# A change to a kernel

A Trainium2 kernel in Tile for eight cores. Each change is traced through the code before it is run; then its result is given, and at the end why.

## The reference

~~~python
import numpy as np
import jax
import jax.numpy as jnp
def _softmax(x, axis=-1):
    return jax.nn.softmax(x, axis=axis)
def _gelu(x):
    return jax.nn.gelu(x, approximate=True)
def _silu(x):
    return jax.nn.silu(x)
def _sigmoid(x):
    return jax.nn.sigmoid(x)
def _layernorm(x, axis=-1, eps=1e-05):
    m = jnp.mean(x, axis=axis, keepdims=True)
    v = jnp.var(x, axis=axis, keepdims=True)
    return (x - m) / jnp.sqrt(v + eps)
def _scatter_add(tgt, idx, src, axis=0):
    return tgt.at[idx].add(src)
def _segment_sum(src, seg, n):
    return jax.ops.segment_sum(src, seg, n)
kernel_name = 'mk_sandwich_d1_jaxref_r8_a41854'
def setup_float32(seed: int=0):
    np.random.seed(seed)
    _w = jnp.asarray
    def _L0_attn_setup():
        import jax, jax.numpy as jnp
        import numpy as np
        from jax import lax
        D_MODEL = 128
        STATE_DIM = 64
        BATCH = 4
        SEQ_LEN = 1024
        def _cayley_eigenvalues(a_params, n):
            half = n // 2
            a_full = jnp.zeros((n,), dtype=a_params.dtype)
            a_full = a_full.at[1:half + 1].set(a_params)
            a_full = a_full.at[half + 1:].set(-a_params[::-1][:n - half - 1])
            a_hat = jnp.fft.fft(a_full)
            omega = jnp.imag(a_hat)
            ones = jnp.ones_like(omega)
            num = lax.complex(ones, -omega)
            den = lax.complex(ones, omega)
            return num / den
        key = jax.random.key(0)
        k1, k2, k3, k4 = jax.random.split(key, 4)
        u = jax.random.normal(k1, (BATCH, SEQ_LEN, D_MODEL), dtype=jnp.float32)
        a_params = jax.random.normal(k2, (STATE_DIM // 2,), dtype=jnp.float32) * 0.1
        B_w = jax.random.normal(k3, (STATE_DIM, D_MODEL), dtype=jnp.float32) / np.sqrt(D_MODEL)
        C_w = jax.random.normal(k4, (D_MODEL, STATE_DIM), dtype=jnp.float32) / np.sqrt(STATE_DIM)
        D = jnp.ones((D_MODEL,), dtype=jnp.float32)
        return {'u': u, 'a_params': a_params, 'B_w': B_w, 'C_w': C_w, 'D': D}
    _L0_attn_in = _L0_attn_setup()
    def _L0_ffn_setup():
        import jax, jax.numpy as jnp
        import numpy as np
        B, S, H = (2, 128, 128)
        E, F = (8, 512)
        GATE_TEMP = 0.1
        key = jax.random.key(0)
        ks = jax.random.split(key, 6)
        s_h = 1.0 / np.sqrt(H)
        s_f = 1.0 / np.sqrt(F)
        return {'hidden_states': jax.random.normal(ks[0], (B, S, H), dtype=jnp.float32), 'w_router': jax.random.normal(ks[1], (H, E), dtype=jnp.float32) * s_h, 'w_gating': jax.random.normal(ks[2], (H, E), dtype=jnp.float32) * s_h, 'w_gate': jax.random.normal(ks[3], (E, H, F), dtype=jnp.float32) * s_h, 'w_up': jax.random.normal(ks[4], (E, H, F), dtype=jnp.float32) * s_h, 'w_down': jax.random.normal(ks[5], (E, F, H), dtype=jnp.float32) * s_f}
    _L0_ffn_in = _L0_ffn_setup()
    _d = {'L0_attn_u': _L0_attn_in['u'], 'L0_attn_a_params': _L0_attn_in['a_params'], 'L0_attn_B_w': _L0_attn_in['B_w'], 'L0_attn_C_w': _L0_attn_in['C_w'], 'L0_attn_D': _L0_attn_in['D'], 'L0_ffn_w_router': _L0_ffn_in['w_router'], 'L0_ffn_w_gating': _L0_ffn_in['w_gating'], 'L0_ffn_w_gate': _L0_ffn_in['w_gate'], 'L0_ffn_w_up': _L0_ffn_in['w_up'], 'L0_ffn_w_down': _L0_ffn_in['w_down']}
    _x0 = _d['L0_attn_u']
    _d['L0_attn_u'] = jax.random.normal(jax.random.fold_in(jax.random.key(0), 1), (16, 512, 128), dtype=_x0.dtype)
    del _x0
    return _d
def reference_float32(L0_attn_u, L0_attn_a_params, L0_attn_B_w, L0_attn_C_w, L0_attn_D, L0_ffn_w_router, L0_ffn_w_gating, L0_ffn_w_gate, L0_ffn_w_up, L0_ffn_w_down):
    def _L0_attn_ref(u, a_params, B_w, C_w, D):
        import jax, jax.numpy as jnp
        import numpy as np
        from jax import lax
        D_MODEL = 128
        STATE_DIM = 64
        BATCH = 4
        SEQ_LEN = 1024
        def _cayley_eigenvalues(a_params, n):
            half = n // 2
            a_full = jnp.zeros((n,), dtype=a_params.dtype)
            a_full = a_full.at[1:half + 1].set(a_params)
            a_full = a_full.at[half + 1:].set(-a_params[::-1][:n - half - 1])
            a_hat = jnp.fft.fft(a_full)
            omega = jnp.imag(a_hat)
            ones = jnp.ones_like(omega)
            num = lax.complex(ones, -omega)
            den = lax.complex(ones, omega)
            return num / den
        batch, seq_len, d = u.shape
        n = B_w.shape[0]
        Bu = jnp.einsum('btd,nd->btn', u, B_w)
        eig = _cayley_eigenvalues(a_params, n)
        t = jnp.arange(seq_len, dtype=jnp.float32)
        kernel = jnp.exp(t[:, None] * jnp.log(eig)[None, :])
        fft_len = 1
        while fft_len < 2 * seq_len:
            fft_len *= 2
        pad = fft_len - seq_len
        kernel_padded = jnp.pad(kernel, ((0, pad), (0, 0)))
        K_hat = jnp.fft.fft(kernel_padded, axis=0)
        Bu_padded = jnp.pad(Bu, ((0, 0), (0, pad), (0, 0))).astype(jnp.complex64)
        Bu_hat = jnp.fft.fft(Bu_padded, axis=1)
        h = jnp.fft.ifft(K_hat[None] * Bu_hat, axis=1).real[:, :seq_len, :]
        y = jnp.einsum('btn,dn->btd', h, C_w) + D * u
        return y
    def _L0_ffn_ref(hidden_states, w_router, w_gating, w_gate, w_up, w_down):
        import jax, jax.numpy as jnp
        import numpy as np
        B, S, H = (2, 128, 128)
        E, F = (8, 512)
        GATE_TEMP = 0.1
        x = hidden_states
        router_probs = jax.nn.softmax(jnp.einsum('bsh,he->bse', x, w_router), axis=-1)
        gate_weights = jax.nn.softmax(jnp.einsum('bsh,he->bse', x, w_gating) / GATE_TEMP, axis=-1)
        g = jnp.einsum('bsh,ehf->ebsf', x, w_gate)
        u = jnp.einsum('bsh,ehf->ebsf', x, w_up)
        h = jax.nn.silu(g) * u
        expert_out = jnp.einsum('ebsf,efh->ebsh', h, w_down)
        cw = router_probs * gate_weights
        cw = cw / (jnp.sum(cw, axis=-1, keepdims=True) + 1e-09)
        out = jnp.einsum('ebsh,bse->bsh', expert_out, cw)
        return out
    x = L0_attn_u
    x = x + _layernorm(_L0_attn_ref(_layernorm(x, axis=-1), L0_attn_a_params, L0_attn_B_w, L0_attn_C_w, L0_attn_D), axis=-1)
    x = x + _layernorm(_L0_ffn_ref(_layernorm(x, axis=-1), L0_ffn_w_router, L0_ffn_w_gating, L0_ffn_w_gate, L0_ffn_w_up, L0_ffn_w_down), axis=-1)
    return x
_drawn_inputs = setup_float32
def setup_float32(seed=0):
    import zlib
    import numpy as np
    out = dict(_drawn_inputs(seed))
    spreads = {'L0_attn_D': (1.0, 0.2)}
    factors = {}
    for name, (base, spread) in spreads.items():
        noise = np.random.default_rng([zlib.crc32(name.encode()), seed]).standard_normal(out[name].shape)
        drawn = base * np.exp(spread * noise) if base else spread * noise
        out[name] = jnp.asarray(drawn.astype(out[name].dtype))
    for name, factor in factors.items():
        out[name] = (out[name] * factor).astype(out[name].dtype)
    return out
def setup_inputs():
    return {k: jnp.asarray(v).astype(jnp.bfloat16) for k, v in setup_float32(0).items()}
def reference(**inputs):
    out = reference_float32(**{k: v.astype(jnp.float32) for k, v in inputs.items()})
    return jax.tree.map(lambda v: v.astype(jnp.bfloat16), out)
~~~

## The kernel

This version passes the check below. Parts that the changes do not touch are left out, as marked.

~~~python
import numpy as np
import ml_dtypes
import concourse.bass as bass
import concourse.tile as tile
from concourse import mybir
from concourse.kernels.custom_comms.operand import get_peer_info
from concourse.libnrt import ArmIdentity
F32 = mybir.dt.float32
BF16 = mybir.dt.bfloat16
ACTF = mybir.ActivationFunctionType
OP = mybir.AluOpType
AX = mybir.AxisListType
ET = mybir.EngineType
P = 128
NSEQ = 2
NJ = 4
T = 512
D = 128
NS = 64
NH = 32
E = 8
F = 512
NC4 = 4
EPS = 1e-5
C_SM, C_FP, C_ID, C_CE, C_PM, C_ON = 0, 64, 128, 256, 384, 512
C_W = 640
def input_shard_spec():
    return {"L0_attn_u": (("core_a", "core_b", "hbm"), None, None)}
# ... lines 29 to 70 left out
def kernel(tc: tile.TileContext, ins: dict, outs: list) -> None:
# ... lines 72 to 86 left out
    cw_scr = [nc.dram_tensor(f"cw_scr{s}", [E, T], BF16) for s in range(NSEQ)]
    blocks = [(0, 0, 4), (1, 0, 2), (1, 2, 1), (1, 3, 1)]
    from contextlib import ExitStack
    with ExitStack() as ctx:
        cpool = ctx.enter_context(tc.tile_pool(name="const", bufs=1))
        spool = ctx.enter_context(tc.tile_pool(name="seq", bufs=2))
        small = ctx.enter_context(tc.tile_pool(name="small", bufs=4))
        hpool = ctx.enter_context(tc.tile_pool(name="hid", bufs=12))
        xwpool = ctx.enter_context(tc.tile_pool(name="xw", bufs=10))
        pps = ctx.enter_context(tc.tile_pool(name="pps", bufs=2, space=bass.MemoryType.PSUM))
        gps = ctx.enter_context(tc.tile_pool(name="gps", bufs=2, space=bass.MemoryType.PSUM))
        ups = ctx.enter_context(tc.tile_pool(name="ups", bufs=2, space=bass.MemoryType.PSUM))
        ops_ = ctx.enter_context(tc.tile_pool(name="ops", bufs=1, space=bass.MemoryType.PSUM))
        every = [cpool.tile([P, 8, nj * D], BF16, name=f"every{k}") for k, (_, _, nj) in enumerate(blocks)]
# ... lines 101 to 108 left out
        x_t = [spool.tile([P, NJ, D], BF16, name="x_t") for _ in range(NSEQ)]
        ca = cpool.tile([P, C_W], BF16, name="ca")
        a3 = cpool.tile([97, 1], BF16, name="a3")
        b_nat = cpool.tile([NS, D], BF16, name="b_nat")
        c_nat = cpool.tile([P, NS], BF16, name="c_nat")
        d_col = cpool.tile([P, 1], BF16, name="d_col")
        wr = cpool.tile([P, 2, E], BF16, name="wr")
        tri_t = cpool.tile([P, 896], BF16, name="tri_t")
        warm = cpool.tile([P, 256], BF16, name="warm")
# ... lines 118 to 124 left out
        nc.sync.dma_start(out=c_nat[:], in_=c_in[:, :])
        nc.gpsimd.dma_start(out=d_col[:], in_=d_in[:].unsqueeze(1))
        nc.gpsimd.dma_start(out=tri_t[:], in_=tri_d[:, :])
        nc.sync.dma_start(out=x_t[1][:], in_=u_in[1].rearrange("(p j) d -> p j d", j=NJ))
        nc.sync.dma_start(out=wr[:, 0, :], in_=wr_in[:, :])
        nc.sync.dma_start(out=wr[:, 1, :], in_=wgt_in[:, :])
        wg = cpool.tile([P, E, F], BF16, name="wg")
        wu = cpool.tile([P, E, F], BF16, name="wu")
        wd = cpool.tile([P, E, NC4, D], BF16, name="wd")
# ... lines 134 to 144 left out
        tjs = cf[:, 0:4]
        nhalf = cf[:, 4:8]
        halfpi = cf[:, 8:9]
        eps_t = cf[:, 9:10]
        EPSB = eps_t
        def tri(j):
            return tri_t[:, (3 - j) * 128 : (3 - j) * 128 + 512]
        wt = ops_.tile([P, 256], F32, name="wt", tag="o1")
        def dummies(n):
            for _ in range(n):
                nc.tensor.matmul(wt[:], lhsT=warm[:, 0:128], rhs=warm[:], start=True, stop=True)
        xT, r1, ag1 = [None] * 2, [None] * 2, [None] * 2
        for s in range(NSEQ):
            r1[s] = small.tile([P, NJ], F32, name="r1")
            ag1[s] = small.tile([P, NJ, 2], F32, name="ag1")
        ve1 = [small.tile([P, NJ], F32, name="ve1") for _ in range(NSEQ)]
        def bn(s, j):
            st = small.tile([P, 6], F32, name="st1", bufs=8)
            nc.vector.bn_stats(out=st[:], in_=x_t[s][:, j])
            return st
        def ag(s, j, st):
            nc.vector.bn_aggr(out=ag1[s][:, j], in_=st[:])
        def r1_pow(s, js):
            sl = slice(js[0], js[-1] + 1)
            nc.gpsimd.tensor_scalar(out=ve1[s][:, sl], in0=ag1[s][:, sl, 1], scalar1=1.0, scalar2=EPS, op0=OP.mult, op1=OP.add)
            nc.gpsimd.tensor_tensor(out=r1[s][:, sl], in0=ve1[s][:, sl], in1=nhalf[:, sl], op=OP.pow)
        def transpose4(src, pool, tag):
            tp = pool.tile([P, T], BF16, name="tp", tag=tag)
            for j in range(NJ):
                nc.tensor.transpose(tp[:, j * P : (j + 1) * P], src(j), ident)
            return tp
        def x_trans(s):
            return transpose4(lambda j: x_t[s][:, j], pps, "pp")
        def x_copy(s, tp):
            xT[s] = spool.tile([P, T], BF16, name="xT")
            nc.scalar.copy(out=xT[s][:], in_=tp[:])
        dummies(10)
        setp = ups.tile([P, 4, P], F32, name="setp", tag="u")
        om = setp[:, 0, 0 : 2 * NH]
        nc.tensor.matmul(om, lhsT=a3[:].broadcast_to([97, P]), rhs=smt, start=True, stop=True, skip_group_check=True)
        w1 = cpool.tile([P, NH], F32, name="w1")
        w0 = cpool.tile([P, NH], F32, name="w0")
        nc.scalar.copy(out=w0[:], in_=om[:, NH:])
        nc.vector.tensor_tensor(out=w1[:], in0=om[:, 0:NH], in1=w0[:], op=OP.max)
        rc = cpool.tile([P, NH], F32, name="rc")
        nc.vector.reciprocal(rc[:], w1[:])
        at = cpool.tile([P, NH], F32, name="at")
        nc.scalar.activation(out=at[:], in_=rc[:], func=ACTF.Arctan, bias=1.0, scale=-2.0)
        tp0 = x_trans(0)
        b2r = cpool.tile([P, P], BF16, name="b2r")
        w_in = cpool.tile([P, 2, P], BF16, name="w_in")
        ct = cpool.tile([NS, P], BF16, name="ct")
        c2 = cpool.tile([P, P], BF16, name="c2")
        dc = cpool.tile([P, P], BF16, name="dc")
        nc.tensor.matmul(setp[:, 1], lhsT=b_nat[:], rhs=perm, start=True, stop=True, skip_group_check=True)
        dummies(3)
        nc.scalar.copy(out=b2r[:], in_=setp[:, 1])
        x_copy(0, tp0)
        nc.tensor.matmul(setp[0:NS, 2], lhsT=c_nat[:], rhs=cent, start=True, stop=True, skip_group_check=True)
        BIG = 12582912.0
        y = cpool.tile([P, NJ, NH], F32, name="y")
        kk = cpool.tile([P, NJ, NH], F32, name="kk")
        ff = cpool.tile([P, NJ, NH], F32, name="ff")
        fa = cpool.tile([P, NJ, NH], F32, name="fa")
        m_t = cpool.tile([P, NJ, 2, 2, NH], BF16, name="m_t")
        st00 = bn(0, 0)
        st01 = bn(0, 1)
        nc.vector.scalar_tensor_tensor(
            out=y[:], in0=at[:].unsqueeze(1).broadcast_to([P, NJ, NH]), scalar=float(np.pi / 4),
            in1=tjs.unsqueeze(2).broadcast_to([P, NJ, NH]), op0=OP.add, op1=OP.mult,
        )
        nc.vector.tensor_tensor(out=dc[:], in0=cent, in1=d_col[:].broadcast_to([P, P]), op=OP.mult)
        nc.vector.tensor_scalar(out=kk[:], in0=y[:], scalar1=BIG, scalar2=BIG, op0=OP.add, op1=OP.subtract)
        ag(0, 0, st00)
        nc.vector.tensor_tensor(out=ff[:], in0=y[:], in1=kk[:], op=OP.subtract)
        ag(0, 1, st01)
        r1_pow(0, [0, 1])
        nc.vector.scalar_tensor_tensor(out=fa[:], in0=ff[:], scalar=-1.0, in1=ff[:], op0=OP.mult, op1=OP.max)
        st02 = bn(0, 2)
        st03 = bn(0, 3)
# ... lines 225 to 227 left out
        bp2 = ups.tile([P, 2, P], F32, name="bp2", tag="u")
        nc.tensor.matmul(bp2[:, 0], lhsT=cent, rhs=b2r[:], start=True, stop=True, skip_group_check=True)
        nc.tensor.matmul(bp2[:, 1], lhsT=cent, rhs=dc[:], start=True, stop=True, skip_group_check=True)
        tp1 = x_trans(1)
        dummies(2)
        nc.scalar.activation(
            out=m_t[:, :, :, 1, :], in_=ff[:].unsqueeze(2).broadcast_to([P, NJ, 2, NH]), func=ACTF.Sin, scale=6.283185
        )
        nc.scalar.copy(out=w_in[:], in_=bp2[:])
        nc.scalar.activation(
            out=m_t[:, :, :, 0, :], in_=fa[:].unsqueeze(2).broadcast_to([P, NJ, 2, NH]), func=ACTF.Sin,
            scale=-6.283185, bias=halfpi,
        )
        nc.scalar.copy(out=ct[:], in_=setp[0:NS, 2])
        HS = [slice(0, 256), slice(256, 512)]
        xd = [spool.tile([P, NJ, P], BF16, name="xd") for _ in range(2)]
        mb = [spool.tile([P, NJ, P], BF16, name="mb") for _ in range(2)]
        ms = [spool.tile([P, T], BF16, name="ms") for _ in range(2)]
        z = [spool.tile([P, T], BF16, name="z") for _ in range(2)]
        dg = [spool.tile([P, NJ, P], BF16, name="dg") for _ in range(2)]
        yc, x1p, sp = [None] * 2, [None] * 2, [None] * 2
        def in_mm(s, k, pool, tag):
            tp = pool.tile([P, NJ, P], F32, name="inp", tag=tag)
            for j in range(NJ):
                nc.tensor.matmul(
                    tp[:, j], lhsT=xT[s][:, j * P : (j + 1) * P], rhs=w_in[:, k], start=True, stop=True,
                    skip_group_check=True,
                )
            return tp
        def mb_j(s, src, j):
            nc.vector.scalar_tensor_tensor(
                out=mb[s][:, j], in0=src[:, j], scalar=r1[s][:, j : j + 1],
                in1=m_t[:, j].rearrange("p h c n -> p (h c n)"), op0=OP.mult, op1=OP.mult,
            )
        def diag_r1(s):
            for j in range(NJ):
                nc.gpsimd.tensor_scalar(
                    out=dg[s][:, j], in0=ident, scalar1=r1[s][:, j : j + 1], scalar2=1.0, op0=OP.mult, op1=OP.mult
                )
        def scan_j(s, j):
            nc.tensor.matmul(sp[s][:], lhsT=mb[s][:, j], rhs=tri(j), start=(j == 0), stop=(j == NJ - 1))
        def yd_mm(s):
            yc[s] = ops_.tile([P, T], F32, name=f"yc{s}", tag=f"o{s}")
            for j in range(NJ):
                nc.tensor.matmul(
                    yc[s][:, j * P : (j + 1) * P], lhsT=xd[s][:, j], rhs=dg[s][:, j], start=(j == 0), stop=False,
                    skip_group_check=True,
                )
        mT = cpool.tile([P, T], BF16, name="mT")
        def ms_v(s, h):
            nc.vector.tensor_tensor(out=ms[s][:, HS[h]], in0=sp[s][:, HS[h]], in1=mT[:, HS[h]], op=OP.mult)
        def ms_mm(s, h):
            nc.tensor.matmul(yc[s][:, HS[h]], lhsT=c2[:], rhs=ms[s][:, HS[h]], start=False, stop=True, skip_group_check=True)
# ... lines 281 to 288 left out
        mtp = pps.tile([P, T], BF16, name="mtp", tag="pp")
        sp[0] = ups.tile([P, T], F32, name="sp", tag="u")
# ... lines 291 to 317 left out
        xft = [spool.tile([P, T], BF16, name="xft") for _ in range(NSEQ)]
        x1s = [None] * 2
        def half(pool, tag, name):
            return pool.tile([P, 256], F32, name=name, tag=tag)
        sq = spool.tile([P, T], BF16, name="sq")
        sq3 = spool.tile([P, T], BF16, name="sq3")
        lnv = cpool.tile([P, T], F32, name="lnv")
        ln3 = cpool.tile([P, T], F32, name="ln3")
        r2b = cpool.tile([P, T], BF16, name="r2b")
        r3b = cpool.tile([P, T], BF16, name="r3b")
        x1c0 = spool.tile([P, T], BF16, name="x1c")
        sp[1] = gps.tile([P, T], F32, name="sp", tag="g")
        v2 = [half(gps, "g", "v2a"), half(ops_, "o1", "v2b")]
        def var_h(dst, src, h):
            nc.tensor.matmul(dst[:], lhsT=onesm, rhs=src[:, HS[h]], start=True, stop=True, skip_group_check=True)
        def ln_h(dst, src, h):
            nc.scalar.activation(out=dst[:, HS[h]], in_=src[:], func=ACTF.Ln, bias=EPSB)
        def exp_h(dst, src, h):
            nc.scalar.activation(out=dst[:, HS[h]], in_=src[:, HS[h]], func=ACTF.Exp, scale=-0.5)
# ... lines 337 to 339 left out
        wt2 = gps.tile([P, 256], F32, name="wt2", tag="g")
        def dummies2(n):
            for _ in range(n):
                nc.tensor.matmul(wt2[:], lhsT=warm[:, 0:128], rhs=warm[:], start=True, stop=True)
# ... lines 344 to 368 left out
        def vcol(src):
            vc = ops_.tile([P, NJ], F32, name="vcol", tag="o0")
            for j in range(NJ):
                nc.tensor.matmul(
                    vc[:, j : j + 1], lhsT=src[:, j * P : (j + 1) * P], rhs=onesm[:, 0:1], start=True, stop=True,
                    skip_group_check=True,
                )
            return vc
        def col_rs(vc, dt):
            l_ = small.tile([P, NJ], F32, name="cl")
            r_ = small.tile([P, NJ], dt, name="cr")
            return l_, r_
        vc0 = vcol(sq3)
        lgp = ups.tile([P, NJ, 2 * E], F32, name="lgp", tag="u")
# ... lines 383 to 392 left out
        exp_h(r3b, ln3, 0)
        nc.scalar.activation(out=r3c[:], in_=r3l[:], func=ACTF.Exp, scale=-0.5)
        exp_h(r3b, ln3, 1)
        dummies2(3)
# ... lines 397 to 399 left out
        ycs = spool.tile([P, T], BF16, name="ycs")
        sqa = spool.tile([P, T], BF16, name="sqa")
        def softmax_delta(lg4, scale_col):
            mx = small.tile([P, NJ, 2], F32, name="mx")
            nc.vector.tensor_reduce(out=mx[:], in_=lg4, axis=AX.X, op=OP.max)
            dl = small.tile([P, NJ, 2, E], F32, name="dl")
            nc.vector.tensor_tensor(
                out=dl[:], in0=lg4, in1=mx[:].unsqueeze(3).broadcast_to([P, NJ, 2, E]), op=OP.subtract
            )
            if scale_col is None:
                return dl
            dl2 = small.tile([P, NJ, 2, E], F32, name="dl2")
            nc.vector.tensor_tensor(
                out=dl2[:].rearrange("p j a e -> p j (a e)"), in0=dl[:].rearrange("p j a e -> p j (a e)"),
                in1=scale_col.unsqueeze(2).broadcast_to([P, NJ, 2 * E]), op=OP.mult,
            )
            return dl2
        dl0 = softmax_delta(lgp[:].rearrange("p j (a e) -> p j a e", a=2), r3c[:])
        for h in range(2):
            nc.vector.tensor_tensor(out=xft[0][:, HS[h]], in0=x1c0[:, HS[h]], in1=r3b[:, HS[h]], op=OP.mult)
        xws = {}
        def softmax_exp(dl):
            ex = small.tile([P, NJ, 2, E], F32, name="ex")
            nc.scalar.activation(out=ex[:, :, 0, :], in_=dl[:, :, 0, :], func=ACTF.Exp)
            nc.scalar.activation(out=ex[:, :, 1, :], in_=dl[:, :, 1, :], func=ACTF.Exp, scale=10.0)
            nc.scalar.preload_act_table_set("silu_and_others")
            return ex
        def combine(ex):
            zz = small.tile([P, NJ, 2], F32, name="zz")
            nc.vector.tensor_reduce(
                out=zz[:].rearrange("p j a -> p (j a)"), in_=ex[:].rearrange("p j a e -> p (j a) e"), axis=AX.X, op=OP.add
            )
            pr = small.tile([P, NJ, E], F32, name="pr")
            nc.vector.tensor_tensor(out=pr[:], in0=ex[:, :, 0, :], in1=ex[:, :, 1, :], op=OP.mult)
            ze = small.tile([P, NJ], F32, name="ze")
            nc.vector.scalar_tensor_tensor(
                out=ze[:], in0=zz[:, :, 0], scalar=1e-9, in1=zz[:, :, 1], op0=OP.mult, op1=OP.mult
            )
            ps_ = small.tile([P, NJ], F32, name="ps_")
            nc.vector.tensor_reduce(out=ps_[:], in_=pr[:], axis=AX.X, op=OP.add)
            dn = small.tile([P, NJ], F32, name="dn")
            nc.vector.tensor_tensor(out=dn[:], in0=ze[:], in1=ps_[:], op=OP.add)
            rd = small.tile([P, NJ], F32, name="rd")
            nc.vector.reciprocal(rd[:], dn[:])
            cw = spool.tile([P, NJ, E], BF16, name="cw")
            nc.vector.tensor_tensor(
                out=cw[:], in0=pr[:], in1=rd[:].unsqueeze(2).broadcast_to([P, NJ, E]), op=OP.mult
            )
            return cw
        cwb = [spool.tile([P, E, T], BF16, name="cwb") for _ in range(NSEQ)]
        cwT = [spool.tile([E, T], BF16, name="cwT") for _ in range(NSEQ)]
        def cw_trans(cw):
            cwp = pps.tile([E, T], BF16, name="cwp", tag="pp")
            for j in range(NJ):
                nc.tensor.transpose(cwp[:, j * P : (j + 1) * P], cw[:, j], ident)
            return cwp
        def cw_spread(s, cwp, cuts):
            nc.vector.tensor_copy(out=cwT[s][:], in_=cwp[:])
            nc.sync.dma_start(out=cw_scr[s][:, :], in_=cwT[s][:])
            for lo, hi in zip(cuts, cuts[1:]):
                nc.sync.dma_start(out=cwb[s][:, lo:hi, :], in_=cw_scr[s][lo:hi, :].partition_broadcast(P))
        def wp_mm(cw, e):
            wp = pps.tile([P, T], F32, name="wp", tag="pp")
            for j in range(NJ):
                nc.tensor.matmul(
                    wp[:, j * P : (j + 1) * P], lhsT=cw[:, j, e : e + 1].broadcast_to([P, P]), rhs=ident,
                    start=True, stop=True, skip_group_check=True,
                )
            return wp
        def new_xw(s, e):
            xws[s, e] = xwpool.tile([P, T], BF16, name="xw")
        def xw_dve(s, e, wp):
            new_xw(s, e)
            nc.vector.tensor_tensor(out=xws[s, e][:], in0=wp[:], in1=xft[s][:], op=OP.mult)
        def xw_pool(s, e, lo=0, hi=T):
            if (s, e) not in xws:
                new_xw(s, e)
            nc.gpsimd.tensor_tensor(
                out=xws[s, e][:, lo:hi], in0=cwb[s][:, e, lo:hi], in1=xft[s][:, lo:hi], op=OP.mult
            )
        def residual_pe(s):
            return transpose4(lambda j: z[s][:, j * P : (j + 1) * P], pps, "pp")
        def residual_sum(s, tp):
            zT = spool.tile([P, NJ, D], BF16, name="zT")
            nc.scalar.copy(out=zT[:].rearrange("p j d -> p (j d)"), in_=tp[:])
            x1 = spool.tile([P, NJ, D], BF16, name="x1")
            nc.gpsimd.tensor_tensor(out=x1[:], in0=x_t[s][:], in1=zT[:], op=OP.add)
            x1s[s] = x1
        def rb_mm(rr):
            rb = pps.tile([P, T], F32, name="rb", tag="pp")
            for j in range(NJ):
                nc.tensor.matmul(
                    rb[:, j * P : (j + 1) * P], lhsT=rr[:, j : j + 1].broadcast_to([P, P]), rhs=ident,
                    start=True, stop=True, skip_group_check=True,
                )
            return rb
        groups = []
        for k, (s, j0, njb) in enumerate(blocks):
# ... lines 498 to 501 left out
        o_ps = [None] * len(blocks)
        sgs, hs_ = {}, {}
        gts = {}
        def part_a(i, act=True):
# ... lines 506 to 510 left out
            g = gps.tile([P, len(cs), w], F32, name="g", tag="g")
# ... lines 512 to 518 left out
        def part_act(i):
            k, s, e, j0, njb, cs = groups[i]
            sgs[i] = hpool.tile([P, len(cs), njb * P], BF16, name="sg")
            nc.scalar.activation(out=sgs[i][:], in_=gts[i][:], func=ACTF.Silu)
        def part_b(i):
            k, s, e, j0, njb, cs = groups[i]
            w = njb * P
            ts = slice(j0 * P, j0 * P + w)
            uu = ups.tile([P, len(cs), w], F32, name="uu", tag="u")
            for n, c in enumerate(cs):
                nc.tensor.matmul(
                    uu[:, n], lhsT=wu[:, e, c::NC4], rhs=xws[s, e][:, ts], start=True, stop=True, skip_group_check=True
                )
            hs_[i] = hpool.tile([P, len(cs), w], BF16, name="h")
            nc.vector.tensor_tensor(out=hs_[i][:], in0=uu[:], in1=sgs[i][:], op=OP.mult)
        def part_c(i):
            if i < 0:
                return
            k, s, e, j0, njb, cs = groups[i]
            if o_ps[k] is None:
                o_ps[k] = ops_.tile([P, njb, D], F32, name=f"ob{k}", tag=f"o{k % 2}")
            for n, c in enumerate(cs):
                for j in range(njb):
                    nc.tensor.matmul(
                        o_ps[k][:, j], lhsT=hs_[i][:, n, j * P : (j + 1) * P], rhs=wd[:, e, c],
                        start=(e == 0 and c == 0 and j == 0), stop=(e == E - 1 and c == NC4 - 1),
                        skip_group_check=True,
                    )
        fins, fag, fr4, fnm = {}, {}, {}, {}
        def fin_stats(k, part):
            s, j0, njb = blocks[k]
            if part == 0:
                fag[k] = small.tile([P, njb, 2], F32, name="ag4")
            js = range(njb) if njb <= 2 else range(2 * part, 2 * part + 2)
            sts = []
            for j in js:
                st = small.tile([P, 6], F32, name="st4")
                nc.vector.bn_stats(out=st[:], in_=o_ps[k][:, j])
                sts.append(st)
            for j, st in zip(js, sts):
                nc.vector.bn_aggr(out=fag[k][:, j], in_=st[:])
        def fin_rs(k):
            njb = blocks[k][2]
            ve = small.tile([P, njb], F32, name="ve4")
            nc.gpsimd.tensor_scalar(out=ve[:], in0=fag[k][:, :, 1], scalar1=1.0, scalar2=EPS, op0=OP.mult, op1=OP.add)
            fr4[k] = small.tile([P, njb], F32, name="r4")
            nc.gpsimd.tensor_tensor(out=fr4[k][:], in0=ve[:], in1=nhalf[:, 0:njb], op=OP.pow)
            nm = small.tile([P, njb], F32, name="nm4a")
            nc.gpsimd.tensor_tensor(out=nm[:], in0=fag[k][:, :, 0], in1=fr4[k][:], op=OP.mult)
            fnm[k] = small.tile([P, njb], F32, name="nm4")
            nc.gpsimd.tensor_scalar(out=fnm[k][:], in0=nm[:], scalar1=-1.0, scalar2=0.0, op0=OP.mult, op1=OP.add)
        def fin_apply(k):
            s, j0, njb = blocks[k]
            oh = spool.tile([P, njb, D], BF16, name="oh")
            for j in range(njb):
                nc.scalar.activation(
                    out=oh[:, j], in_=o_ps[k][:, j], func=ACTF.Identity, scale=fr4[k][:, j : j + 1],
                    bias=fnm[k][:, j : j + 1],
                )
            fins[k] = spool.tile([P, njb, D], BF16, name="fin")
            nc.gpsimd.tensor_tensor(out=fins[k][:], in0=oh[:], in1=x1s[s][:, j0 : j0 + njb], op=OP.add)
        def final_last(k):
            s, j0, njb = blocks[k]
            st = small.tile([P, 6], F32, name="st4")
            ag_ = small.tile([P, 2], F32, name="agl")
            nc.vector.bn_stats(out=st[:], in_=o_ps[k][:, 0])
            nc.vector.bn_aggr(out=ag_[:], in_=st[:])
            l4 = small.tile([P, 1], F32, name="l4")
            r4 = small.tile([P, 1], F32, name="r4l")
            nc.scalar.activation(out=l4[:], in_=ag_[:, 1:2], func=ACTF.Ln, bias=EPSB)
            nc.scalar.activation(out=r4[:], in_=l4[:], func=ACTF.Exp, scale=-0.5)
            oc = spool.tile([P, D], F32, name="oc")
            nc.vector.tensor_scalar(
                out=oc[:], in0=o_ps[k][:, 0], scalar1=ag_[:, 0:1], scalar2=None, op0=OP.subtract
            )
            fins[k] = spool.tile([P, njb, D], BF16, name="fin")
            nc.vector.scalar_tensor_tensor(
                out=fins[k][:, 0], in0=oc[:], scalar=r4[:, 0:1], in1=x1s[s][:, j0], op0=OP.mult, op1=OP.add
            )
            send(k, fins[k])
        def send(k, fin):
            s, j0, njb = blocks[k]
            fin2 = fin[:].rearrange("p j d -> p (j d)")
            ov = out[:, :, :].rearrange("(r s) (p j) d -> s p r (j d)", s=NSEQ, j=NJ)
            for arm in tc.SwitchCoreId([ET.Pool, ET.SP], n=128):
                rank = arm.logical % 8
                base = arm.logical - rank
                ids = [ArmIdentity(i, n=128) for i in range(128)]
                tgt = next(a for a in ids if a.logical == base)
                pi = get_peer_info(arm.pa, tgt.pa)
                cc.remote_dma(
                    every[k][:, rank], fin2, remote_sem=cc.sems[k],
                    pid=tgt.pa.pnc, routing_id=tgt.pa.rid, dma_engine_mask=pi.peer_dma_mask,
                )
                if rank == 0:
                    tot = 0
                    for r in range(8):
                        src = next(a for a in ids if a.logical == base + r)
                        tot += bin(get_peer_info(src.pa, tgt.pa).peer_dma_mask).count("1")
                    cc.wait_inc(cc.sems[k], tot, acquire=[every[k][:]])
                    nc.sync.dma_start(out=ov[s][:, :, j0 * D : (j0 + njb) * D], in_=every[k][:])
        LC = 3
        V = {}
        part_a(0, act=False)
        part_a(1, act=False)
        ex0 = softmax_exp(dl0)
        part_act(0)
        part_act(1)
        cw0 = combine(ex0)
        wp0 = wp_mm(cw0, 0)
        nc.vector.tensor_copy(out=ycs[:], in_=yc[1][:])
        cwp0 = cw_trans(cw0)
        xw_dve(0, 0, wp0)
        cw_spread(0, cwp0, [3, 5, E])
        nc.vector.tensor_tensor(out=sqa[:], in0=ycs[:], in1=ycs[:], op=OP.mult)
        V["wp1"] = wp_mm(cw0, 1)
        xw_dve(0, 1, V["wp1"])
        sched = {}
        def at_(i, f):
            sched.setdefault(i, []).append(f)
        def st(name, f):
            def run():
                V[name] = f()
            return run
        def x1c_mm():
            x1p[1] = pps.tile([P, T], F32, name="x1p", tag="pp")
            nc.tensor.matmul(x1p[1][:], lhsT=cent, rhs=xT[1][:], start=True, stop=False, skip_group_check=True)
            nc.tensor.matmul(x1p[1][:], lhsT=ident, rhs=z[1][:], start=False, stop=True, skip_group_check=True)
        def x1_act():
            V["sqb"] = spool.tile([P, T], BF16, name="sqb")
            V["x1c"] = spool.tile([P, T], BF16, name="x1c")
            nc.scalar.activation(out=V["sqb"][:], in_=x1p[1][:], func=ACTF.Square)
            nc.scalar.copy(out=V["x1c"][:], in_=x1p[1][:])
        def var_mm(src):
            vp = pps.tile([P, NJ], F32, name="vp", tag="pp")
            for j in range(NJ):
                nc.tensor.matmul(
                    vp[:, j : j + 1], lhsT=src[:, j * P : (j + 1) * P], rhs=onesm[:, 0:1],
                    start=True, stop=True, skip_group_check=True,
                )
            return vp
        def pow_col(vp):
            ve = small.tile([P, NJ], F32, name="ve3")
            nc.vector.tensor_scalar(out=ve[:], in0=vp[:], scalar1=EPS, scalar2=None, op0=OP.add)
            rr = small.tile([P, NJ], BF16, name="rr3")
            nc.gpsimd.tensor_tensor(out=rr[:], in0=ve[:], in1=nhalf, op=OP.pow)
            return rr
        def bc_copy(src):
            dst = xwpool.tile([P, T], BF16, name="bcs", bufs=2)
            nc.scalar.copy(out=dst[:], in_=src[:])
            return dst
        def xw_pool2(s, e, wps):
            new_xw(s, e)
            nc.gpsimd.tensor_tensor(out=xws[s, e][:], in0=wps[:], in1=xft[s][:], op=OP.mult)
        def logits1():
            lg = pps.tile([P, NJ, 2, E], F32, name="lg", tag="pp")
            for j in range(NJ):
                nc.tensor.matmul(
                    lg[:, j], lhsT=xft[1][:, j * P : (j + 1) * P], rhs=wr[:].rearrange("p a e -> p (a e)"),
                    start=True, stop=True, skip_group_check=True,
                )
            return lg
        at_(0, st("vp2", lambda: var_mm(sqa)))
        at_(0, st("rr2", lambda: pow_col(V["vp2"])))
        at_(1, st("wp2", lambda: wp_mm(cw0, 2)))
        at_(1, st("wps", lambda: bc_copy(V["wp2"])))
        at_(2, lambda: xw_pool2(0, 2, V["wps"]))
        at_(3, st("rb2", lambda: rb_mm(V["rr2"])))
        at_(3, st("rbs", lambda: bc_copy(V["rb2"])))
        at_(4, lambda: nc.gpsimd.tensor_tensor(out=z[1][:], in0=ycs[:], in1=V["rbs"][:], op=OP.mult))
        at_(5, lambda: xw_pool(0, 3))
        at_(7, x1c_mm)
        at_(7, x1_act)
        at_(7, lambda: xw_pool(0, 4))
        at_(9, st("vp", lambda: var_mm(V["sqb"])))
        at_(9, st("rr3", lambda: pow_col(V["vp"])))
        at_(10, lambda: xw_pool(0, 5))
        at_(12, st("rb3", lambda: rb_mm(V["rr3"])))
        at_(12, st("rbs3", lambda: bc_copy(V["rb3"])))
        at_(13, lambda: nc.gpsimd.tensor_tensor(out=xft[1][:], in0=V["x1c"][:], in1=V["rbs3"][:], op=OP.mult))
        at_(14, lambda: xw_pool(0, 6))
        at_(15, lambda: xw_pool(0, 7))
        at_(16, st("lg", logits1))
        at_(16, st("dl", lambda: softmax_delta(V["lg"][:], None)))
        at_(18, st("ex", lambda: softmax_exp(V["dl"])))
        at_(20, st("cw", lambda: combine(V["ex"])))
        at_(22, st("cwp", lambda: cw_trans(V["cw"])))
        at_(22, lambda: cw_spread(1, V["cwp"], [1, 3, 5, E]))
        at_(24, st("wq", lambda: wp_mm(V["cw"], 0)))
        at_(24, st("wqs", lambda: bc_copy(V["wq"])))
        at_(25, lambda: xw_pool2(1, 0, V["wqs"]))
        at_(26, st("tz0", lambda: residual_pe(0)))
        at_(26, lambda: residual_sum(0, V["tz0"]))
        for n, e in enumerate(range(1, 5)):
            at_(29 + n, lambda e=e: xw_pool(1, e))
        for n, e in enumerate(range(5, 8)):
            at_(36 + n, lambda e=e: xw_pool(1, e))
        at_(42, st("tz1", lambda: residual_pe(1)))
        at_(42, lambda: residual_sum(1, V["tz1"]))
        for k, last_i in ((0, 31), (1, 47), (2, 55)):
            b = last_i + LC
            njb = blocks[k][2]
            at_(b, lambda k=k: fin_stats(k, 0))
            if njb > 2:
                at_(b + 1, lambda k=k: fin_stats(k, 1))
            b += 1 if njb > 2 else 0
            at_(b, lambda k=k: fin_rs(k))
            b += 3
            at_(b, lambda k=k: fin_apply(k))
            b += 2
            at_(b, lambda k=k: send(k, fins[k]))
        extra_a = {10: 1, 13: 1, 16: 1}
        skip_a = {19: 1, 20: 1, 21: 1}
        na = 2
        for i in range(len(groups)):
            if i >= 1:
                for _ in range(1 + extra_a.get(i, 0) - skip_a.get(i, 0)):
                    part_a(na)
                    na += 1
# ... lines 738 to 743 left out
        for i in range(len(groups) - LC, len(groups)):
            part_c(i)
        final_last(len(blocks) - 1)
~~~

## The check

Each version is built for the chip and then run in the instruction-level simulator with its race detector on. The run must end, and the outputs must be finite and agree with the reference within bounds. A version can fail by a data race, a semaphore race, a deadlock, NaN or inf, wrong values, a read of memory that it has not written, or a refusal by the build. The simulator fills memory that was never written with NaN and refuses most reads of bytes that still belong to an earlier tile. Tile gives a tile its slot at its first write; tiles of one tag take their slots in the order in which the code first writes them, while other ready work may be reordered; a deadlock over slots is found when the kernel is built. The race detector takes semaphore waits and drains, with what follows from them, as order. Queue order serves between TensorE's matmuls and transposes, except in the row-tile case below; on another engine it does not order a compute instruction's write after an earlier compute instruction's read, whatever the distance. It also counts as data races, when nothing orders them, two engines on one PSUM bank and 32-partition quadrant, reads included; two matmuls from different row tiles of one tiling mode into one bank and quadrant; and two Pool instructions in which different Q7 cores both read or both write the same 16 partitions, the cores being counted from each operand's start partition. A wait on an engine's compute instruction covers its earlier compute instructions. Most reads of SBUF or PSUM bytes last written under another tensor's name are refused, padding included.

## Change 1, to the kernel above

~~~diff
--- before.py
+++ after.py
@@ -146,7 +146,7 @@
         nhalf = cf[:, 4:8]
         halfpi = cf[:, 8:9]
         eps_t = cf[:, 9:10]
-        EPSB = eps_t
+        EPSB = EPS
         def tri(j):
             return tri_t[:, (3 - j) * 128 : (3 - j) * 128 + 512]
         wt = ops_.tile([P, 256], F32, name="wt", tag="o1")
@@ -182,6 +182,7 @@
         setp = ups.tile([P, 4, P], F32, name="setp", tag="u")
         om = setp[:, 0, 0 : 2 * NH]
         nc.tensor.matmul(om, lhsT=a3[:].broadcast_to([97, P]), rhs=smt, start=True, stop=True, skip_group_check=True)
+        dummies(1)
         w1 = cpool.tile([P, NH], F32, name="w1")
         w0 = cpool.tile([P, NH], F32, name="w0")
         nc.scalar.copy(out=w0[:], in_=om[:, NH:])
@@ -191,6 +192,7 @@
         at = cpool.tile([P, NH], F32, name="at")
         nc.scalar.activation(out=at[:], in_=rc[:], func=ACTF.Arctan, bias=1.0, scale=-2.0)
         tp0 = x_trans(0)
+        dummies(1)
         b2r = cpool.tile([P, P], BF16, name="b2r")
         w_in = cpool.tile([P, 2, P], BF16, name="w_in")
         ct = cpool.tile([NS, P], BF16, name="ct")
@@ -229,7 +231,6 @@
         nc.tensor.matmul(bp2[:, 0], lhsT=cent, rhs=b2r[:], start=True, stop=True, skip_group_check=True)
         nc.tensor.matmul(bp2[:, 1], lhsT=cent, rhs=dc[:], start=True, stop=True, skip_group_check=True)
         tp1 = x_trans(1)
-        dummies(2)
         nc.scalar.activation(
             out=m_t[:, :, :, 1, :], in_=ff[:].unsqueeze(2).broadcast_to([P, NJ, 2, NH]), func=ACTF.Sin, scale=6.283185
         )
@@ -424,28 +425,28 @@
             nc.scalar.activation(out=ex[:, :, 1, :], in_=dl[:, :, 1, :], func=ACTF.Exp, scale=10.0)
             nc.scalar.preload_act_table_set("silu_and_others")
             return ex
-        def combine(ex):
+        rds, rd2s = [None] * 2, [None] * 2
+        def mix(ex):
+            pr = spool.tile([P, NJ, E], BF16, name="pr")
+            nc.vector.tensor_tensor(out=pr[:], in0=ex[:, :, 0, :], in1=ex[:, :, 1, :], op=OP.mult)
+            return pr
+        def norm(s, ex, pr):
             zz = small.tile([P, NJ, 2], F32, name="zz")
             nc.vector.tensor_reduce(
                 out=zz[:].rearrange("p j a -> p (j a)"), in_=ex[:].rearrange("p j a e -> p (j a) e"), axis=AX.X, op=OP.add
             )
-            pr = small.tile([P, NJ, E], F32, name="pr")
-            nc.vector.tensor_tensor(out=pr[:], in0=ex[:, :, 0, :], in1=ex[:, :, 1, :], op=OP.mult)
+            ps_ = small.tile([P, NJ], F32, name="ps_")
+            nc.vector.tensor_reduce(out=ps_[:], in_=pr[:], axis=AX.X, op=OP.add)
             ze = small.tile([P, NJ], F32, name="ze")
             nc.vector.scalar_tensor_tensor(
                 out=ze[:], in0=zz[:, :, 0], scalar=1e-9, in1=zz[:, :, 1], op0=OP.mult, op1=OP.mult
             )
-            ps_ = small.tile([P, NJ], F32, name="ps_")
-            nc.vector.tensor_reduce(out=ps_[:], in_=pr[:], axis=AX.X, op=OP.add)
             dn = small.tile([P, NJ], F32, name="dn")
             nc.vector.tensor_tensor(out=dn[:], in0=ze[:], in1=ps_[:], op=OP.add)
-            rd = small.tile([P, NJ], F32, name="rd")
-            nc.vector.reciprocal(rd[:], dn[:])
-            cw = spool.tile([P, NJ, E], BF16, name="cw")
-            nc.vector.tensor_tensor(
-                out=cw[:], in0=pr[:], in1=rd[:].unsqueeze(2).broadcast_to([P, NJ, E]), op=OP.mult
-            )
-            return cw
+            rds[s] = cpool.tile([P, NJ], F32, name=f"rd{s}")
+            nc.vector.reciprocal(rds[s][:], dn[:])
+            rd2s[s] = cpool.tile([P, NJ], F32, name=f"rdsq{s}")
+            nc.vector.tensor_tensor(out=rd2s[s][:], in0=rds[s][:], in1=rds[s][:], op=OP.mult)
         cwb = [spool.tile([P, E, T], BF16, name="cwb") for _ in range(NSEQ)]
         cwT = [spool.tile([E, T], BF16, name="cwT") for _ in range(NSEQ)]
         def cw_trans(cw):
@@ -559,10 +560,16 @@
                 nc.vector.bn_aggr(out=fag[k][:, j], in_=st[:])
         def fin_rs(k):
             njb = blocks[k][2]
+            s, j0, _ = blocks[k]
+            js = slice(j0, j0 + njb)
+            vs = small.tile([P, njb], F32, name="vs4")
+            nc.gpsimd.tensor_tensor(out=vs[:], in0=fag[k][:, :, 1], in1=rd2s[s][:, js], op=OP.mult)
             ve = small.tile([P, njb], F32, name="ve4")
-            nc.gpsimd.tensor_scalar(out=ve[:], in0=fag[k][:, :, 1], scalar1=1.0, scalar2=EPS, op0=OP.mult, op1=OP.add)
-            fr4[k] = small.tile([P, njb], F32, name="r4")
-            nc.gpsimd.tensor_tensor(out=fr4[k][:], in0=ve[:], in1=nhalf[:, 0:njb], op=OP.pow)
+            nc.gpsimd.tensor_scalar(out=ve[:], in0=vs[:], scalar1=1.0, scalar2=EPS, op0=OP.mult, op1=OP.add)
+            r4 = small.tile([P, njb], F32, name="r4")
+            nc.gpsimd.tensor_tensor(out=r4[:], in0=ve[:], in1=nhalf[:, 0:njb], op=OP.pow)
+            fr4[k] = small.tile([P, njb], F32, name="fr4")
+            nc.gpsimd.tensor_tensor(out=fr4[k][:], in0=r4[:], in1=rds[s][:, js], op=OP.mult)
             nm = small.tile([P, njb], F32, name="nm4a")
             nc.gpsimd.tensor_tensor(out=nm[:], in0=fag[k][:, :, 0], in1=fr4[k][:], op=OP.mult)
             fnm[k] = small.tile([P, njb], F32, name="nm4")
@@ -585,11 +592,12 @@
             nc.vector.bn_aggr(out=ag_[:], in_=st[:])
             l4 = small.tile([P, 1], F32, name="l4")
             r4 = small.tile([P, 1], F32, name="r4l")
-            nc.scalar.activation(out=l4[:], in_=ag_[:, 1:2], func=ACTF.Ln, bias=EPSB)
+            nc.scalar.activation(out=l4[:], in_=ag_[:, 1:2], func=ACTF.Ln, bias=EPSB, scale=rd2s[s][:, j0 : j0 + 1])
             nc.scalar.activation(out=r4[:], in_=l4[:], func=ACTF.Exp, scale=-0.5)
             oc = spool.tile([P, D], F32, name="oc")
             nc.vector.tensor_scalar(
-                out=oc[:], in0=o_ps[k][:, 0], scalar1=ag_[:, 0:1], scalar2=None, op0=OP.subtract
+                out=oc[:], in0=o_ps[k][:, 0], scalar1=ag_[:, 0:1], scalar2=rds[s][:, j0 : j0 + 1],
+                op0=OP.subtract, op1=OP.mult,
             )
             fins[k] = spool.tile([P, njb, D], BF16, name="fin")
             nc.vector.scalar_tensor_tensor(
@@ -624,15 +632,11 @@
         ex0 = softmax_exp(dl0)
         part_act(0)
         part_act(1)
-        cw0 = combine(ex0)
+        cw0 = mix(ex0)
         wp0 = wp_mm(cw0, 0)
-        nc.vector.tensor_copy(out=ycs[:], in_=yc[1][:])
         cwp0 = cw_trans(cw0)
         xw_dve(0, 0, wp0)
-        cw_spread(0, cwp0, [3, 5, E])
-        nc.vector.tensor_tensor(out=sqa[:], in0=ycs[:], in1=ycs[:], op=OP.mult)
-        V["wp1"] = wp_mm(cw0, 1)
-        xw_dve(0, 1, V["wp1"])
+        cw_spread(0, cwp0, [2, 4, E])
         sched = {}
         def at_(i, f):
             sched.setdefault(i, []).append(f)
@@ -678,43 +682,48 @@
                     start=True, stop=True, skip_group_check=True,
                 )
             return lg
-        at_(0, st("vp2", lambda: var_mm(sqa)))
-        at_(0, st("rr2", lambda: pow_col(V["vp2"])))
-        at_(1, st("wp2", lambda: wp_mm(cw0, 2)))
-        at_(1, st("wps", lambda: bc_copy(V["wp2"])))
-        at_(2, lambda: xw_pool2(0, 2, V["wps"]))
-        at_(3, st("rb2", lambda: rb_mm(V["rr2"])))
-        at_(3, st("rbs", lambda: bc_copy(V["rb2"])))
-        at_(4, lambda: nc.gpsimd.tensor_tensor(out=z[1][:], in0=ycs[:], in1=V["rbs"][:], op=OP.mult))
-        at_(5, lambda: xw_pool(0, 3))
-        at_(7, x1c_mm)
-        at_(7, x1_act)
-        at_(7, lambda: xw_pool(0, 4))
-        at_(9, st("vp", lambda: var_mm(V["sqb"])))
-        at_(9, st("rr3", lambda: pow_col(V["vp"])))
-        at_(10, lambda: xw_pool(0, 5))
-        at_(12, st("rb3", lambda: rb_mm(V["rr3"])))
-        at_(12, st("rbs3", lambda: bc_copy(V["rb3"])))
-        at_(13, lambda: nc.gpsimd.tensor_tensor(out=xft[1][:], in0=V["x1c"][:], in1=V["rbs3"][:], op=OP.mult))
-        at_(14, lambda: xw_pool(0, 6))
-        at_(15, lambda: xw_pool(0, 7))
-        at_(16, st("lg", logits1))
-        at_(16, st("dl", lambda: softmax_delta(V["lg"][:], None)))
-        at_(18, st("ex", lambda: softmax_exp(V["dl"])))
-        at_(20, st("cw", lambda: combine(V["ex"])))
-        at_(22, st("cwp", lambda: cw_trans(V["cw"])))
-        at_(22, lambda: cw_spread(1, V["cwp"], [1, 3, 5, E]))
-        at_(24, st("wq", lambda: wp_mm(V["cw"], 0)))
-        at_(24, st("wqs", lambda: bc_copy(V["wq"])))
-        at_(25, lambda: xw_pool2(1, 0, V["wqs"]))
+        def early1():
+            nc.vector.tensor_copy(out=ycs[:], in_=yc[1][:])
+        def early2():
+            nc.vector.tensor_tensor(out=sqa[:], in0=ycs[:], in1=ycs[:], op=OP.mult)
+        at_(0, st("wp1", lambda: wp_mm(cw0, 1)))
+        at_(0, early1)
+        at_(1, lambda: xw_dve(0, 1, V["wp1"]))
+        at_(1, early2)
+        at_(2, st("vp2", lambda: var_mm(sqa)))
+        at_(2, st("rr2", lambda: pow_col(V["vp2"])))
+        at_(3, lambda: norm(0, ex0, cw0))
+        at_(5, st("rb2", lambda: rb_mm(V["rr2"])))
+        at_(5, st("rbs", lambda: bc_copy(V["rb2"])))
+        at_(5, lambda: xw_pool(0, 2))
+        at_(6, lambda: nc.gpsimd.tensor_tensor(out=z[1][:], in0=ycs[:], in1=V["rbs"][:], op=OP.mult))
+        at_(7, lambda: xw_pool(0, 3))
+        at_(9, x1c_mm)
+        at_(9, x1_act)
+        at_(9, lambda: xw_pool(0, 4))
+        at_(11, st("vp", lambda: var_mm(V["sqb"])))
+        at_(11, st("rr3", lambda: pow_col(V["vp"])))
+        at_(12, lambda: xw_pool(0, 5))
+        at_(14, st("rb3", lambda: rb_mm(V["rr3"])))
+        at_(14, st("rbs3", lambda: bc_copy(V["rb3"])))
+        at_(15, lambda: nc.gpsimd.tensor_tensor(out=xft[1][:], in0=V["x1c"][:], in1=V["rbs3"][:], op=OP.mult))
+        at_(16, lambda: xw_pool(0, 6))
+        at_(17, lambda: xw_pool(0, 7))
+        at_(18, st("lg", logits1))
+        at_(18, st("dl", lambda: softmax_delta(V["lg"][:], None)))
+        at_(20, st("ex", lambda: softmax_exp(V["dl"])))
+        at_(22, st("cw", lambda: mix(V["ex"])))
+        at_(23, st("cwp", lambda: cw_trans(V["cw"])))
+        at_(23, lambda: cw_spread(1, V["cwp"], [0, 2, 4, E]))
+        at_(24, lambda: norm(1, V["ex"], V["cw"]))
         at_(26, st("tz0", lambda: residual_pe(0)))
         at_(26, lambda: residual_sum(0, V["tz0"]))
-        for n, e in enumerate(range(1, 5)):
+        for n, e in enumerate(range(0, 4)):
             at_(29 + n, lambda e=e: xw_pool(1, e))
-        for n, e in enumerate(range(5, 8)):
+        for n, e in enumerate(range(4, 8)):
             at_(36 + n, lambda e=e: xw_pool(1, e))
-        at_(42, st("tz1", lambda: residual_pe(1)))
-        at_(42, lambda: residual_sum(1, V["tz1"]))
+        at_(45, st("tz1", lambda: residual_pe(1)))
+        at_(45, lambda: residual_sum(1, V["tz1"]))
         for k, last_i in ((0, 31), (1, 47), (2, 55)):
             b = last_i + LC
             njb = blocks[k][2]
@@ -723,12 +732,12 @@
                 at_(b + 1, lambda k=k: fin_stats(k, 1))
             b += 1 if njb > 2 else 0
             at_(b, lambda k=k: fin_rs(k))
-            b += 3
+            b += 6 if k == 0 else 4
             at_(b, lambda k=k: fin_apply(k))
-            b += 2
+            b += 3 if k == 0 else 2
             at_(b, lambda k=k: send(k, fins[k]))
-        extra_a = {10: 1, 13: 1, 16: 1}
-        skip_a = {19: 1, 20: 1, 21: 1}
+        extra_a = {12: 1, 15: 1, 18: 1}
+        skip_a = {21: 1, 22: 1, 23: 1}
         na = 2
         for i in range(len(groups)):
             if i >= 1:
~~~

### Trace

1. The hunks, in diff order.
   - `EPSB = EPS`: the Ln bias becomes a float instead of the column `cf[:, 9:10]`.
   - `dummies(1)` is added twice and `dummies(2)` removed once. These are PE writes to `wt`, tag o1.
   - `combine` becomes `mix` (bf16 `pr`, spool) plus `norm`, which writes `rd{s}` and `rdsq{s}` in cpool, [P,4] F32.
   - `fin_rs` gains `vs4` and `fr4` (small) and two Pool multiplies.
   - `final_last`: Ln takes a pointer scale, and `oc` a second scalar.
   - Prologue: the `ycs`, `sqa` and `wp1` work moves into the schedule, and cuts become `[2, 4, E]`.
   - Schedule: entries shift, `xw_pool2` is no longer called, and sequence 1 cuts become `[0, 2, 4, E]`.
   - Delays: `b += 6 if k == 0 else 4` and `b += 3 if k == 0 else 2`.
   - `extra_a` and `skip_a` shift by two.

2. `EPSB`. Is a float legal as an ACTIVATE bias? The Trainium skill's ScalarE page gives scale and bias as immediates or [128,1] pointer operands. The kernel already has `bias=1.0` on Arctan. How the builder materialises 1e-5 is not printed. The value is unchanged, but a small doubt stays about the build.

3. Dummies. Each reads `warm` and writes all of `wt[:]` with start and stop. `dummies(10)` comes first, so `wt` already holds its o1 slot. The additions precede every printed later use of o1, and PE queue order covers writes to one tile from one row tile. Nothing is read from `wt`. Closed.

4. Does deferring the normalisation keep the mathematics? The old weight was pr·rd with rd = 1/(ps + 1e-9·z0·z1). Each rd belongs to one token, so the expert sum is o = Σ pr·expert and the true value is rd·o. Its variance is rd²·var(o). `fin_rs` forms `vs = var*rd2`, adds EPS, takes the power, then `fr4 = r4*rd` and `nm = mean*fr4`, negated. The result is rd(o−m)/sqrt(rd²var+EPS), which is right. `final_last` computes Ln(rd2·var + EPS), Exp(−0.5·), and oc = (o−m)·rd. For k=3, j0=3 selects column 3 of `rds[1]`, also right.

5. Operand checks. The `oc` scalars `ag_[:, 0:1]` and `rds[...]` are both F32, so they share a dtype, as the Trainium skill's VectorE page asks of two pointer scalars. `o_ps` is the one PSUM input. The Pool operands in `fin_rs` are all SBUF, [P,njb], from partition 0. The reduction of bf16 `pr` goes to F32 `ps_`. Closed.

6. Who writes `rds` first? `norm(0)` runs at i=3; `fin_rs(0)` runs at 31+3+1=35. `norm(1)` runs at 24; `fin_rs(1)` at 50 and `fin_rs(2)` at 58. The four names in cpool are distinct. The two `pr` tiles fit spool's two slots, and `ex0` is read by `norm(0)` before the second `ex` is created at 20. Closed.

7. Are the `cwb` reads covered? For sequence 0 the cuts write [2:4] and [4:8]; `xw_pool` reads e=2..7, while e=0 and e=1 come from `xw_dve`. For sequence 1 the cuts write [0:2], [2:4], [4:8]; reads are e=0..7. Every row has a writer.

8. Do the `xws` exist in time for `part_b`? The `last_i` values 31, 47, 55 give 32, 16, 8 and 8 groups, 64 in all.
   - Block 0, e = i//4: e=1 is needed at 4 and made at 1; e=2 at 8, made at 5; e=7 at 28, made at 17.
   - Block 1: (1,0) is needed at 32 and made at 29; (1,3) at 38, made at 32; (1,4) at 40, made at 36; (1,7) at 46, made at 39.
   - The xw tag has ten slots. The eleventh tile, (1,2) at 31, takes the slot of (0,0), last read by group 3.

9. PSUM tags. In "pp" the order is wp0, cwp0, wp1 (0), vp2 (2), rb2 (5), x1p (9), vp (11), rb3 (14), lg (18), cwp (23), tz0, tz1. Each tile's reader precedes the reuse two tiles later. Tag o1: `yc[1]` is now read by `early1` at 0, and `ob1` is first written by `part_c(32)` at about 35. No cycle appears.

10. `xft[1]` is written at 15 and read by `logits1` at 18. `x1s[1]` is made at 45, before `fin_apply(1)` at 54. The extras at 12, 15, 18 are undone by the skips at 21, 22, 23, so `part_a(32)` is called near i=31, after `xft[1]`. The body of `part_a` is partly left out.

11. Is every scheduled action reached? The driver is `for i in range(len(groups))`, so i runs 0 to 63.
   - k=0: b=34, stats at 34 and 35, `fin_rs` 35, apply 41, send 44.
   - k=1: b=50, apply 54, send 56.
   - k=2: b=55+3=58, `fin_rs` 58, apply 58+4=62, send 62+2=64.
   The former delays gave apply 61 and send 63, the last trip. Now `at_(64, send(2))` has an index past the loop's end.

12. Does anything printed run entry 64? After the driver stand `for i in range(len(groups) - LC, len(groups)): part_c(i)` and `final_last(len(blocks) - 1)`, which sends only k=3. Neither touches `sched`. Lines 738 to 743 are left out and would have to hold the ordinary dispatch; a tail dispatch there is not shown, and under the former delays none was needed.

13. What follows if entry 64 is never called? `fin_apply(2)` still computes `fins[2]`, but no `cc.remote_dma` fills `every[2]`, and rank 0 never runs `nc.sync.dma_start(out=ov[s][:, :, j0 * D : ...], in_=every[k][:])` for block (1,2,1). Column group j=2 of each second sequence has no other writer, because block 1 covers j=0..1 and block 3 covers j=3. No wait on `cc.sems[2]` is issued either, so no engine is left hanging by the missing increment. Those output elements stay unwritten and hold the simulator's NaN fill.

14. Weighing. The algebra, slots, PSUM order and new operands close. The float bias is a lesser doubt at build time. The strongest fault on the printed lines is the send of block 2 at index 64 in a 64-trip loop; it does not depend on schedule, only on the unprinted dispatch lines. The forecast is NaN in the unwritten output block, with a pass left possible if those lines drain the remaining entry.

Verdict before the run: it produces NaN or inf (chance of passing: 42 in 100).

### Result

The version gave wrong values.

~~~text
AssertionError: relative error 3.526749e-01 > 2e-2
assert 0.35267493432533836 < 0.02
~~~

## Trying a fix

Steps 11 and 12 found it: `send(2)` is filed at 64 and never runs. Block 2 is one eighth of the output; zeros there would give a relative error near sqrt(1/8) = 0.354, against the message's 0.35267. Delay `3 - k` files it at 63, keeping both other sends.

~~~diff
--- before.py
+++ after.py
@@ -735,5 +735,5 @@
             b += 6 if k == 0 else 4
             at_(b, lambda k=k: fin_apply(k))
-            b += 3 if k == 0 else 2
+            b += 3 - k
             at_(b, lambda k=k: send(k, fins[k]))
         extra_a = {12: 1, 15: 1, 18: 1}
~~~

The delays become 3, 2 and 1, so the sends fall at 44, 56 and 63, with `fin_apply(2)` still at 62 and ahead of its send. Index 63 is the one that the send of block 2 had before the change. No tile or space is added. The near match with one missing eighth leaves little room for a second numerical fault; a race in the send of block 2, which did not run, is the remaining risk. Chance of passing: 93 in 100.

The patched version passed the check.

The run confirms that filing the send at 63 restores block 2; the patched version was not run on a chip. It cures the fault and keeps the change's delays for the other two sends. It gives up one of the two trips between `fin_apply(2)` and its send. A shorter wait after `fin_rs(2)` was another place to mend. The statement that `send(2)` never runs rests on the printed loop bound; the dispatch is left out.

## Why change 1 failed

An action keyed past the last trip never runs unless something after the loop calls what is left. The rule comes from the printed `for i in range(len(groups))`; the dispatch itself is in the left-out lines 738 to 743, and the pass bears the rule out. Before the change, the smaller delays kept the last scheduled send on the last trip. By the code, a chip too would leave that eighth unwritten, so it would keep whatever the buffer held before.

The trace in hindsight. Steps 11 and 12 found the cause. Step 13 went wrong at "Those output elements stay unwritten and hold the simulator's NaN fill": it applied the check's sentence on never-written memory to the output tensor without testing it. The finite error shows that this output did not end as NaN. Step 14 and the verdict carried the same mistake into the forecast.

Before the run, the printed code did show the size of the loss: `blocks` gives eight j-groups over two sequences, with one missing. What an unwritten output holds at the start is not in the kernel, so NaN and wrong values should both have stayed open.

Step 2's doubt about the float bias, repeated in step 14, is not a fault in the build or the simulator: the patched version keeps `EPSB = EPS`. These counts of steps 8 and 10 hold on a recount: 64 groups, `part_a(32)` at i = 31, eleventh xw tile (1,2) at 31.

To carry over. When the delays or entries of a schedule keyed by loop index move, or the loop gets shorter, add up the last entry of each chain and compare it with the loop's last trip; a final store past it, with nothing to call it after the loop, silently leaves its share of the output unwritten. Do not take an unwritten output for NaN without evidence.
